# A change to a kernel

A Trainium2 kernel in raw Bass. Each change is traced through the code before it is run; then its result is given, and at the end why.

## The inputs

The reference program's inputs, by name, type and shape:

~~~text
x: float32 [12500, 64]
src: int32 [200000]
dst: int32 [200000]
edge_attr_16: float32 [200000, 16]
edge_attr_32: float32 [200000, 32]
edge_weight: float32 [200000]
L1_gnn_u: float32 [16, 1]
L1_gnn_W1: float32 [97, 128]
L1_gnn_b1: float32 [128]
L1_gnn_W2: float32 [128, 64]
L1_gnn_b2: float32 [64]
L2_gnn_W1: float32 [64, 64]
L2_gnn_b1: float32 [64]
L2_gnn_W2: float32 [64, 64]
L2_gnn_b2: float32 [64]
L3_gnn_W_node: float32 [64, 64]
L3_gnn_W_edge: float32 [16, 4]
L3_gnn_attn_src: float32 [4, 16]
L3_gnn_attn_dst: float32 [4, 16]
L3_gnn_ln_gamma: float32 [64]
L3_gnn_ln_beta: float32 [64]
~~~

## The kernel

This version passes the check below. Parts that the changes do not touch are left out, as marked.

~~~python
import concourse.bass as bass
from concourse import mybir
from contextlib import ExitStack
P = 128
N_NODES, N_EDGES, D = 12500, 200000, 64
KN = -(-N_NODES // P)
NP = KN * P
J = 16
Q = 4
NB = -(-N_EDGES // (P * 2 * J))
L = NB * 2 * J
R = 4
NBLK = 2 * NB
CHUNKS = tuple((c, min(c + P, L)) for c in range(0, L, P))
TURNS, REST = NBLK // R, NBLK % R
EP = P * L
E32, E16, HEADS, HID = 32, 16, 4, 128
HD = D // HEADS
LOW = 128
HIGH = NP // LOW
TW = D + E32 + 1
W01 = D + 2 * E32
W3 = D + HEADS
W3S = D + 2 * HEADS
HS = HD + 1
GT = 4
PARTS = ((0, 28), (28, 56), (56, 84), (84, KN))
# ... lines 28 to 33 left out
ADDED = {
    "state": 2 * NB, "stored0": 16 * NB, "stored1": 16 * NB,
# ... lines 36 to 39 left out
    "onehots": 2 * NB, "onehots_used": 2 * NB, "flag": 1, "flagrow": 1, "chain": (J - 1) * NBLK,
}
PASSES, CONVS = ("src", "c1", "c2", "at"), ("c1", "c2", "at")
ORDER = dict.fromkeys(ADDED, PASSES)
ORDER.update(dict.fromkeys((*(f"gathered{r}" for r in range(R)), "table", "table_out", "chain"),
                           CONVS))
ORDER.update(dict.fromkeys(("onehots", "onehots_used"), ("dst", "src")))
ORDER.update(dict.fromkeys(("flag", "flagrow"), ("dst", "src")))
def upto(stage, name):
    return ORDER[name].index(stage) * ADDED[name]
# ... lines 50 to 63 left out
NORM_STEPS = ("centre", "square", "var", "scale")
# ... lines 65 to 76 left out
class Steps:
# ... lines 78 to 81 left out
    def done(self, ins):
        ins.then_inc(self.sem, 1)
# ... lines 84 to 91 left out
def program(nc, a, out):
    with ExitStack() as ctx:
        def sb(name, shape, dt=f32):
            return ctx.enter_context(nc.sbuf_tensor(name, shape, dt))
        def ps(name, shape):
            return ctx.enter_context(nc.psum_tensor(name, shape, f32))
# ... lines 98 to 102 left out
        adst_at_start = dram("adst_at_start", (EP, HEADS))
# ... lines 104 to 108 left out
        table = {"c1": dram("table_c1", (NP, D)), "c2": dram("table_c2", (NP, D)),
                 "at": dram("table_at", (NP, W3))}
        adst_table = dram("adst_table", (NP, HEADS))
        bound = {(o, w): dram(f"{w}_{o}", (HIGH, LOW)) for o in ("src", "dst") for w in ("start", "end")}
        x = sb("x", [P, KN * D])
        hrows = sb("hrows", [P, KN * W3])
# ... lines 115 to 118 left out
        digits = {(o, w): sb(f"{w}_{o}", [P, L + J], bf16) for o in ("src", "dst") for w in ("hi", "lo")}
        same_dst = sb("same_dst", [P, L])
# ... lines 121 to 130 left out
        conv_rows = hrows[:, KN * HEADS:KN * HEADS + KN * D]
        before = sb("before", [P, P])
        after = sb("after", [P, P])
# ... lines 134 to 138 left out
        nstart = {o: sb(f"nstart_{o}", [P, KN]) for o in ("src", "dst")}
        nend = {o: sb(f"nend_{o}", [P, KN]) for o in ("src", "dst")}
        has = {o: sb(f"has_{o}", [P, KN]) for o in ("src", "dst")}
        end_i = {o: sb(f"end_i_{o}", [P, KN], i32) for o in ("src", "dst")}
# ... lines 143 to 146 left out
        flagrow = {o: sb(f"flagrow_{o}", [P, P]) for o in ("src", "dst")}
# ... lines 148 to 157 left out
        first_end = {o: sb(f"first_end_{o}", [P, 1]) for o in ("src", "dst")}
        fix_from = {o: sb(f"fix_from_{o}", [P, 1], i32) for o in ("src", "dst")}
        fix_to = {o: sb(f"fix_to_{o}", [P, 1], i32) for o in ("src", "dst")}
        fix_tmp = sb("fix_tmp", [P, 2])
        fix_rows = sb("fix_rows", [P, W01])
        fix_exp = sb("fix_exp", [P, 2 * HEADS])
# ... lines 164 to 174 left out
        wedge = sb("wedge", [P, J // 2 * HEADS])
# ... lines 176 to 180 left out
        first_adst = sb("first_adst", [P, HEADS])
# ... lines 182 to 186 left out
        def carve(tensor, parts, dt=f32):
            at, got = 0, {}
            for name, size in parts:
                got[name] = tensor[:, at:at + size]
                at += size
            assert at <= tensor.shape[1], at
            return got
        cut = carve(arena_b, [("onehot", 2 * J * (LOW + HIGH) // 2), *((f"rows{r}", J * TW) for r in range(R)),
# ... lines 195 to 202 left out
        hi_in = [cut[f"hi{h}"].bitcast(bf16)[0:HIGH, :] for h in range(2)]
        early = carve(arena_a, [("zeros", J * D), ("ih", Q * HIGH // 2), ("il", Q * LOW // 2),
                                ("xs0", J * D), ("xs1", J * D), ("xb0", J * D), ("xb1", J * D),
                                ("ids0", J * P), ("ids1", J * P), ("hi_t1", J * P)])
        ranking = carve(hrows, [("snap0", J * LOW), ("snap1", J * LOW), ("hi_t0", J * P)])
# ... lines 208 to 213 left out
        hi_turned = early["hi_t1"].bitcast(bf16)[:, 0:len(CHUNKS) * P]
        zeros = early["zeros"]
        xs = [early[f"xs{h}"].rearrange("p (j f) -> p j f", f=D) for h in range(2)]
        xb = [early[f"xb{h}"].rearrange("p (j f) -> p j f", f=D) for h in range(2)]
        iota_hi = early["ih"].bitcast(bf16).rearrange("p (n t) -> p n t", t=Q)
        iota_lo = early["il"].bitcast(bf16).rearrange("p (n t) -> p n t", t=Q)
        def in_groups(table):
            return table.rearrange("p (g n) t -> p g n t", g=1).to_broadcast([P, J // Q, table.shape[1], Q])
        def spread(digit, n):
            return digit.rearrange("p (g o t) -> p g o t", o=1, t=Q).to_broadcast([P, J // Q, n, Q])
        def one(onehot, k):
            return onehot[:, k // Q, :, k % Q]
        late = carve(hrows, [(f"tb{h}", J * TW) for h in range(R)])
# ... lines 227 to 250 stand in the diff
                S[name] = sem(name)
            return S[name]
        mrep = chunk_max_t[:, 0:W3S]
        work = carve(arena_b, [("t0", GT * P), ("t1", GT * P), ("r0", GT * P), ("r1", GT * P),
                               ("y", PK * D), ("y1", PK * D), ("s", PK * D), ("adst", KN * HEADS), ("e", PK * HEADS)])
        block = ctx.enter_context(nc.Block())
        def by_head(rows3):
            return rows3[:, :, 0:W3].rearrange("p k (c d) -> p k c d", d=HS)
        def slots(name):
            return late[name].rearrange("p (c j) -> p c j", j=J + 1)
        def rows_of(dram_ap, w):
            return dram_ap[0:EP, :].rearrange("(p l) w -> p (l w)", p=P)
        def scattered(n):
# ... lines 264 to 267 left out
        def _(sp):
            src_v = a["src"].rearrange("(p l) -> p l", p=P)
            dst_v = a["dst"].rearrange("(p l) -> p l", p=P)
# ... lines 271 to 282 left out
            sp.dma_start(rows_of(adst_at_start, HEADS).rearrange("p (n z) -> p n z", n=7),
                         bf(zeros[:, 0:L * HEADS // 7], 7)).then_inc(s("zeroed"), 16)
            for g, rows_g in states.items():
# ... lines 286 to 300 left out
            for two in range(2):
                half = slice(two * D, (two + 1) * D)
                sp.dma_start(wc["c1"][half, half], a["L2_W1"]).then_inc(wl, 16)
                sp.dma_start(wc["c2"][half, half], a["L2_W2"]).then_inc(wl, 16)
                sp.dma_start(wc["at"][half, half], a["W_node"]).then_inc(wl, 16)
                sp.dma_start(bc1[half, :], col(a["L2_b1"])).then_inc(wl, 16)
            sp.dma_start(bc2[:, :], rep(a["L2_b2"])).then_inc(wl, 16)
            sp.wait_ge(s("wedge_zero"), 1)
            for j in range(J // 2):
                sp.dma_start(wedge[j * E16:(j + 1) * E16, j * HEADS:(j + 1) * HEADS], a["W_edge"])\
# ... lines 311 to 317 left out
            for to, held in ((ids_rows, ids_turned), (hi_rows, hi_turned)):
                sp.dma_start(to[0:whole, :].rearrange("(c t) p -> t c p", t=P),
                             held[:, 0:whole].rearrange("t (c p) -> t c p", p=P)).then_inc(s("ids_out"), 16)
                sp.dma_start(to[whole:L, :], held[0:rest, whole:whole + P]).then_inc(s("ids_out"), 16)
            for n, o in enumerate(("dst", "src")):
# ... lines 323 to 340 left out
            for n in range(NBLK):
# ... lines 342 to 352 left out
            load_a32(NBLK - 1)
            for n in range(NBLK, NBLK + R):
# ... lines 355 to 363 left out
            def body(i, blocks=R, more=True):
                for h in range(blocks):
                    if more:
                        if later(i) or h >= 2:
                            sp.wait_ge(s("state"), i * R + h - 1)
# ... lines 369 to 371 left out
            def write_src(b, h):
                sp.wait_ge(s("state"), b + 1)
# ... lines 374 to 385 left out
            def write(i, h, g, w):
                sp.wait_ge(s("state"), upto(g, "state") + i * 2 + h + 1)
# ... lines 388 to 394 left out
            for g, w in (("c1", D), ("c2", D), ("at", W3S)):
                tw = W3 if g == "at" else D
                for p in range(len(PARTS)):
                    c0, c1 = columns(p)
                    sp.wait_ge(s("table"), upto(g, "table") + p + 1)
# ... lines 400 to 403 left out
                if g == "at":
                    sp.dma_start(adst_table.rearrange("(p k) w -> p (k w)", p=P), work["adst"])\
                      .then_inc(s("adst_table_out"), 16)
                    sp.wait_ge(s("adst_scattered"), 16 * KN)
                    sp.dma_start(arena_b[:, 0:L * HEADS], rows_of(adst_at_start, HEADS))\
# ... lines 409 to 412 left out
                if g == "at":
                    for n in range(3):
                        load_a16(n)
                    for n in range(NBLK):
                        write(n // 2, n % 2, g, w)
                        if n + 3 < NBLK:
# ... lines 419 to 429 left out
        def _(pool):
# ... lines 431 to 451 left out
            first_ends("dst", dst_i[:, 1:2])
            for n in range(NBLK):
# ... lines 454 to 461 left out
            def node_states(g, w, o):
                for h in range(2):
                    pool.wait_ge(s(f"stored{h}"), upto(g, f"stored{h}") + 16 * NB)
                pool.indirect_dma_start(out=fix_rows[:, 0:w], out_offset=None, in_=states[g],
                                        in_offset=AT(ap=fix_from[o][:, 0:1], axis=0)).then_inc(s("fix_in"), 16)
                pool.wait_ge(s("chunk_end"), upto(g, "chunk_end") + 1)
                pool.wait_ge(s("fixed"), upto(g, "fixed") + 1)
# ... lines 469 to 471 left out
                pool.wait_ge(s("fix_out"), upto(g, "fix_out") + 16)
# ... lines 473 to 483 left out
            for g, w in (("c1", D), ("c2", D), ("at", W3)):
                if g == "at":
                    for p in range(len(PARTS)):
                        pool.wait_ge(s("table"), upto("at", "table") + p + 1)
                        for k in range(*columns(p)):
                            pool.indirect_dma_start(out=adst_at_start, out_offset=AT(ap=start_i[:, k:k + 1], axis=0),
                                                    in_=work["adst"][:, k * HEADS:(k + 1) * HEADS], in_offset=None,
                                                    bounds_check=EP - 1, oob_is_err=False)\
                                .then_inc(s("adst_scattered"), 16)
                    pool.wait_ge(s("adst_table_out"), 16)
                    pool.indirect_dma_start(out=first_adst[:, :], out_offset=None, in_=adst_table,
                                            in_offset=AT(ap=dst_i[:, 1:2], axis=0))\
                        .then_inc(s("first_adst_in"), 16)
# ... lines 497 to 503 stand in the diff
                        pool.indirect_dma_start(out=gb[r][:, k * w:(k + 1) * w], out_offset=None, in_=table[g],
                                                in_offset=AT(ap=src_i[:, n * J + k:n * J + k + 1], axis=0))\
                            .then_inc(s(f"gathered{r}"), 16)
                node_states(g, W3S if g == "at" else D, "dst")
        roots = [0]
        def rstd(act, p):
            c0, c1 = columns(p)
            roots[0] += 1
            act.wait_ge(s("var"), roots[0])
            act.activation(stat2[:, c0:c1], stat2[:, c0:c1], ACT.Sqrt).then_inc(s("root"), 1)
        def turned_act(act, g, p, i):
            n, rows_in, q = turned_size(g, p, i), (3 * E32 if g == "mlp" else P), (FIRST[g, p] + i) % 2
            act.wait_ge(s("turned"), FIRST[g, p] + i + 1)
            to, got = work[f"t{q}"][0:rows_in, 0:n * P], bank[1 + q][0:rows_in, 0:n * P]
            if g == "c2":
                ins = act.activation(to, got, ACT.Relu, bias=bc1[:, 0:1])
            else:
                ins = act.activation(to, got, ACT.Copy)
            ins.then_inc(s("group_t"), 1)
        def hidden_act(act, p, i):
            n, at = groups(p)[i][1], FIRST_MLP["mlp", p] + i
            act.wait_ge(s("mlp_hid"), at + 1)
            act.activation(work[f"r{at % 2}"][:, 0:n * P], bank[3 + at % 2][:, 0:n * P], ACT.Relu, bias=b1[:, 0:1])\
               .then_inc(s("mlp_r"), 1)
        def dense_act(act, g, p):
            for i in range(len(groups(p))):
                turned_act(act, g, p, i)
        def attention_act(act):
            def mask_of(n):
                act.activation(msk[n % 2][:, 0:HEADS * (J + 1)].rearrange("p (c j) -> p c j", j=J + 1)[:, :, 1:J + 1],
                               bf(same_dst[:, n * J:(n + 1) * J], HEADS), ACT.Copy).then_inc(s("at_mask"), 1)
            def edges_turned(n):
                act.wait_ge(s("edges_turned"), n + 1)
                if n >= 2:
                    act.wait_ge(s("edges_scored"), n - 1)
                act.activation(a16t[n % 2], p_turned[n % 2], ACT.Copy).then_inc(s("edges_t"), 1)
            act.wait_ge(s("at_begun"), 1)
            mask_of(0)
            edges_turned(0)
            for n in range(NBLK):
                if n + 1 < NBLK:
                    if n:
                        act.wait_ge(s("at_args"), n)
                    mask_of(n + 1)
# ... lines 548 to 556 stand in the diff
            act.wait_ge(s("at_fix_args"), 1)
            act.activation(fix_exp[:, :], fix_exp[:, :], ACT.Exp).then_inc(s("at_fix_exp"), 1)
        @block.scalar
        def _(act):
            for c, (t0, t1) in enumerate(CHUNKS):
                w = t1 - t0
                act.wait_ge(s("ids_spread"), 2 * c + 1)
                act.activation(ids_turned[0:w, c * P:(c + 1) * P], bank[1 + c % 3][0:w, 0:P], ACT.Copy)\
                    .then_inc(s("ids_copied"), 1)
                act.wait_ge(s("ids_spread"), 2 * c + 2)
                act.activation(hi_turned[0:w, c * P:(c + 1) * P], bank[4 + c % 3][0:w, 0:P], ACT.Copy)\
                    .then_inc(s("ids_copied"), 1)
            act.wait_ge(s("w_loaded"), 16)
            act.activation(decay[:, :], decay[:, :], ACT.Exp, scale=-1.0).then_inc(s("decay_ready"), 1)
            def snapped(n):
                act.wait_ge(s("hist_added"), n + 1)
                for q in range(J // Q):
                    ins = act.activation(snap[n % 2][:, q * Q * LOW:(q + 1) * Q * LOW], hist4[q], ACT.Copy)
                ins.then_inc(s("snap_ready"), 1)
            def hi_t_of(n):
# ... lines 577 to 580 left out
                act.activation(hi_t[n % 2], digit, ACT.Relu, bias=ones[0:HIGH, 0:1], scale=-1.0)\
# ... lines 582 to 584 left out
            for n in range(NBLK):
                if n + 1 < NBLK:
# ... lines 587 to 590 left out
                for k in range(J):
# ... lines 592 to 594 left out
                    ins = act.activation(rows[n % R][:, k, 0:D], xb[n % 2][:, k, :], ACT.Copy, scale=decay[:, t:t + 1])
                ins.then_inc(s("scaled"), 1)
# ... lines 597 to 599 left out
            for g, p in DENSE:
# ... lines 601 to 608 left out
                elif (g, p) == ("c1", len(PARTS) - 2):
# ... lines 610 to 622 left out
        def _(pe):
            for n, o in enumerate(("dst", "src")):
                if n == 0:
                    pe.wait_ge(s("consts"), 1)
                    pe.wait_ge(s("ids_ready"), 1)
                    for c, (t0, t1) in enumerate(CHUNKS):
                        if c >= 3:
                            pe.wait_ge(s("ids_copied"), 2 * (c - 3) + 2)
                        pe.matmul(bank[1 + c % 3][0:t1 - t0, 0:P], src_f[:, t0:t1], ident[:, :], start=True, stop=True,
                                  is_transpose=True).then_inc(s("ids_spread"), 1)
                        pe.matmul(bank[4 + c % 3][0:t1 - t0, 0:P], digits["src", "hi"][:, t0:t1], ident_b[:, :],
# ... lines 634 to 637 left out
                streams = 1 if o == "dst" else J
                if o == "dst":
# ... lines 640 to 643 left out
                def body(i):
                    for h in range(2):
                        pe.wait_ge(s("onehots"), upto(o, "onehots") + i * 2 + h + 1)
                        for k in range(J):
                            last = pe.matmul(hist[k % streams], one(oh_hi[h], k), one(oh_lo[h], k), start=False, stop=False)
                        last.then_inc(s("onehots_used"), 1)
                turns(pe, body)
                if o == "dst":
                    last = pe.matmul(hist[0], zero_b[:, 0:HIGH], zero_b[:, 0:LOW], start=False, stop=True)
                else:
                    for q in range(J // Q):
                        last = pe.matmul(hist4[q], zero_b[:, 0:HIGH], bf(zero_b[:, 0:LOW], Q), start=False, stop=True)
                last.then_inc(s("hist_ready"), 1)
# ... lines 657 to 659 left out
                if o == "dst":
# ... lines 661 to 664 left out
            for q in range(J // Q):
                last = pe.matmul(hist4[q], ident[0:HIGH, 0:HIGH], bases[:, q * Q * LOW:(q + 1) * Q * LOW], start=True,
                                 stop=True)
            last.then_inc(s("hist_added"), 1)
            for n in range(NBLK):
# ... lines 670 to 672 left out
                for k in range(J):
                    last = pe.matmul(hist[k], one(oh_hi[h], k), one(oh_lo[h], k), start=False, stop=True,
                                     skip_group_check=True)
                last.then_inc(s("hist_added"), 1)
                pe.wait_ge(s("hi_t_ready"), n + 1)
                for q in range(J // Q):
                    if n:
                        pe.wait_ge(s("selected"), (n - 1) * (J // Q) + q + 1)
                    for k in range(q * Q, (q + 1) * Q):
                        at = slice(k * P, (k + 1) * P)
                        last = pe.matmul(p_cnt[q][:, k % Q * P:(k % Q + 1) * P], hi_t[h][:, at], snap[h][:, at],
                                         start=True, stop=True)
                    last.then_inc(s("counted"), 1)
            def flagrow_src():
                pe.wait_ge(s("flag"), upto("src", "flag") + 1)
                pe.matmul(p_small[:, 128:256], ones[:, :], diag[:, :], start=True, stop=True)\
                  .then_inc(s("flagrow"), 1)
            def carries(g, w):
                pe.wait_ge(s("chunk_end"), upto(g, "chunk_end") + 1)
# ... lines 692 to 698 left out
                pe.wait_ge(s("carry_t"), upto(g, "carry_t") + 1)
# ... lines 700 to 708 left out
            def turn_group(g, p, i):
# ... lines 710 to 713 left out
                for t in range(n):
                    rows_in = source(g, c0 + t * (1 if g == "mlp" else 2))
                    last = pe.matmul(bank[1 + q][0:rows_in.shape[1], t * P:(t + 1) * P], rows_in, ident[:, :],
                                     start=True, stop=True, is_transpose=True)
                last.then_inc(s("turned"), 1)
            def dense(g, p):
# ... lines 720 to 722 left out
                for i in range(len(groups(p))):
# ... lines 724 to 726 left out
                    if g == "mlp":
                        m = FIRST_MLP[g, p] + i
                        pe.matmul(bank[3 + m % 2][:, 0:n * P], w1[:, :], turned, start=True, stop=True)\
# ... lines 730 to 737 left out
                    for t in range(n):
                        w_out = w.shape[1]
                        last = pe.matmul(bank[5 + at % 2][:, t * w_out:(t + 1) * w_out], turned[:, t * P:(t + 1) * P], w[:, :],
                                         start=True, stop=True)
                    last.then_inc(s("prod"), 1)
# ... lines 743 to 753 left out
            half = J // 2 * E16
            def turn_edges(n):
# ... lines 756 to 759 left out
                for m in range(2):
                    last = pe.matmul(p_turned[h][:, m * P:(m + 1) * P], a16[h][:, m * half:(m + 1) * half], ident[:, :],
                                     start=True, stop=True, is_transpose=True)
                last.then_inc(s("edges_turned"), 1)
            pe.wait_ge(s("at_begun"), 1)
            pe.wait_ge(s("wedge_in"), 16 * (J // 2))
            for n in range(NBLK):
# ... lines 767 to 770 left out
                for m in range(2):
                    last = pe.matmul(p_score[n % 2][:, m * J // 2 * HEADS:(m + 1) * J // 2 * HEADS],
                                     a16t[n % 2][:, m * P:(m + 1) * P], wedge[:, :], start=True, stop=True)
                last.then_inc(s("edges_scored"), 1)
            carries("at", W3S)
        @block.vector
        def _(v):
            chain = [0]
            def link(ins):
                chain[0] += 1
                ins.then_inc(s("v_chain"), 1)
                v.wait_ge(s("v_chain"), chain[0])
# ... lines 783 to 803 left out
            for o, ids in (("dst", dst_i[:, 1:L + 1]), ("src", src_in)):
                link(v.tensor_scalar(t_i, ids, LOW - 1, None, ALU.bitwise_and))
                link(v.tensor_copy(digits[o, "lo"][:, 0:L], t_i))
                link(v.tensor_scalar(t_i, ids, -LOW, None, ALU.bitwise_and))
                link(v.tensor_copy(digits[o, "hi"][:, 0:L], t_i))
                for w in ("hi", "lo"):
                    link(v.memset(digits[o, w][:, L:L + J], 0.0))
# ... lines 811 to 813 left out
            link(v.tensor_tensor(same_dst[:, :], dst_i[:, 1:L + 1], dst_i[:, 0:L], ALU.is_equal))
# ... lines 815 to 832 left out
            def of_dst():
                link(v.tensor_tensor(degree[:, :], nend["dst"][:, :], nstart["dst"][:, :], ALU.subtract))
                link(v.tensor_scalar(degree[:, :], degree[:, :], 1.0, None, ALU.add))
                tell("degree_ready")
                link(v.tensor_scalar(tmpk[:, :], has["dst"][:, :], -NOWHERE, NOWHERE, ALU.mult, ALU.add))
                link(v.tensor_tensor(tmpk[:, :], tmpk[:, :], nstart["dst"][:, :], ALU.add))
# ... lines 839 to 841 left out
                link(v.tensor_tensor(flag[:, :], flag[:, :], same_dst[:, 0:1], ALU.mult))
# ... lines 843 to 845 left out
                v.wait_ge(s("flagrow"), upto("dst", "flagrow") + 1)
                link(v.tensor_copy(flagrow["dst"][:, :], p_small[:, 128:256]))
            for n, o in enumerate(("dst", "src")):
                def body(i):
                    for h in range(2):
                        if later(i):
                            v.wait_ge(s("onehots_used"), upto(o, "onehots_used") + i * 2 + h - 1)
                        elif n:
                            v.wait_ge(s("onehots_used"), NB * 2)
                        at = bass.ds(blk(i, h) * J, J)
                        v.tensor_tensor(oh_hi[h], in_groups(iota_hi), spread(digits[o, "hi"][:, at], HIGH), ALU.is_equal)
                        v.tensor_tensor(oh_lo[h], in_groups(iota_lo), spread(digits[o, "lo"][:, at], LOW), ALU.is_equal)\
# ... lines 858 to 862 left out
                if o == "dst":
# ... lines 864 to 884 left out
                if o == "dst":
                    of_dst()
            def onehots_of(n):
                h, at = n % 2, slice(n * J, (n + 1) * J)
                v.tensor_tensor(oh_hi[h], in_groups(iota_hi), spread(digits["src", "hi"][:, at], HIGH), ALU.is_equal)
                v.tensor_tensor(oh_lo[h], in_groups(iota_lo), spread(digits["src", "lo"][:, at], LOW), ALU.is_equal)\
# ... lines 891 to 895 left out
            def stage_a(n, q):
                h = n % 2
                for k in range(q * Q, (q + 1) * Q):
                    t = n * J + k
                    old = xb[h][:, k - 1, :] if k else xb[1 - h][:, J - 1, :] if n else first_row[:, :]
                    if t:
                        v.wait_ge(s("v_tiles"), t)
                    v.scalar_tensor_tensor(out=xb[h][:, k, :], in0=old, scalar=same_dst[:, t:t + 1],
# ... lines 904 to 927 left out
            for n in range(NBLK + 1):
                if n < NBLK:
# ... lines 930 to 934 left out
                for q in range(J // Q):
                    if n < NBLK:
# ... lines 937 to 941 left out
                if n + 1 < NBLK:
# ... lines 943 to 945 left out
            fix_index("dst", same_dst[:, 0:1])
# ... lines 947 to 952 left out
            WS = D + E32
# ... lines 954 to 957 left out
            def caps(h, step):
                if step == 0:
# ... lines 960 to 962 left out
            for ins in same_src(0, edge_ends[:, 0:1]):
                link(ins)
            link(caps(0, 0))
            link(caps(0, 1))
            def body(i, blocks=R):
                c2.turn(i)
                for h in range(blocks):
# ... lines 970 to 973 left out
                    if later(i) or h:
                        v.wait_ge(s("state"), i * R + h)
                    for k in range(J):
                        new = st[q][:, k * W01:(k + 1) * W01]
                        if k:
                            old = st[q][:, (k - 1) * W01:k * W01]
                        elif not later(i) and h == 0:
                            old = chunk_end[:, :]
                        else:
                            old = st[1 - q][:, (J - 1) * W01:J * W01]
# ... lines 984 to 993 left out
                        xk = c2.done(v.scalar_tensor_tensor(out=new[:, 0:WS], in0=old[:, 0:WS],
# ... lines 995 to 998 left out
                        ins = v.scalar_tensor_tensor(out=new[:, WS:W01], in0=old[:, WS:W01],
                                                     scalar=cap_blk[:, q, k:k + 1],
                                                     in1=tb[h][:, k, D:WS], op0=ALU.min, op1=ALU.max)
                        if k < J - 1:
                            mk = c2.done(ins)
                        else:
                            ins.then_inc(s("state"), 1)
                assert blocks < R or c2.k == c2.per, (c2.k, c2.per)
            turns(v, body, NB * 2 // R)
            body(NB * 2 // R, 2)
            def chunk_ends(g, w):
                v.wait_ge(s("state"), upto(g, "state") + NB * 2)
# ... lines 1011 to 1019 left out
            v.wait_ge(s("flagrow"), upto("src", "flagrow") + 1)
            v.wait_ge(s("end_t"), upto("src", "end_t") + 1)
            link(v.tensor_copy(flagrow["src"][:, :], p_small[:, 128:256]))
# ... lines 1023 to 1031 left out
            v.wait_ge(s("carry"), upto("src", "carry") + 1)
# ... lines 1033 to 1053 left out
            def norm_step(step, p, y3, z3):
                c0, c1 = columns(p)
                s3 = local("s", p)
                mean, var = stat1[:, c0:c1], stat2[:, c0:c1]
                if step == "centre":
                    link(v.tensor_reduce(mean, y3, AX.X, ALU.add))
                    link(v.tensor_scalar(mean, mean, 1.0 / D, None, ALU.mult))
                elif step == "square":
                    link(v.tensor_tensor(z3, y3, bc(mean, D), ALU.subtract))
                    link(v.tensor_tensor(s3, z3, z3, ALU.mult))
                elif step == "var":
                    link(v.tensor_reduce(var, s3, AX.X, ALU.add))
# ... lines 1066 to 1072 left out
            def layer_norm(p, y3, z3):
                for step in NORM_STEPS:
                    norm_step(step, p, y3, z3)
# ... lines 1076 to 1079 left out
            link(v.tensor_tensor(tmpk[:, :], nend["src"][:, :], nstart["src"][:, :], ALU.subtract))
# ... lines 1081 to 1084 left out
            def take_group(g, p, i, to_rows):
                (c0, n), at = groups(p)[i], FIRST[g, p] + i
                v.wait_ge(s("prod"), at + 1)
                to_rows(c0, n, bank[5 + at % 2][:, 0:n * D]).then_inc(s("out_read"), 1)
# ... lines 1089 to 1105 left out
            def in_heads(c0, n, prod):
                to = hrows[:, c0 * W3:(c0 + n) * W3].rearrange("p (t c) -> p t c", c=W3)
                return v.tensor_copy(by_head(to)[:, :, :, 0:HD], prod.rearrange("p (t c d) -> p t c d", c=HEADS, d=HD))
# ... lines 1109 to 1117 left out
            def after_mlp(p, step):
                y3 = local("y1" if p % 2 else "y", p)
                if step == "centre":
                    link(v.tensor_tensor(y3, y3, part(x, p), ALU.add))
                norm_step(step, p, y3, part(x, p))
                if step == "scale":
                    tell("rows_made")
            def beside_takes(steps, g, p, to_rows):
                for i in range(max(len(steps), len(groups(p)))):
                    if i < len(steps):
                        do, p_of, step = steps[i]
                        do(p_of, step)
# ... lines 1130 to 1132 left out
            def before_mlp(p, step):
                norm_step(step, p, part(x, p), part(x, p))
            last = len(PARTS) - 1
            from_src(0)
            for p in range(len(PARTS)):
                steps = [(after_mlp, p - 1, step) for step in NORM_STEPS if p]
                steps += [(before_mlp, p, step) for step in NORM_STEPS]
                beside_takes(steps, "mlp", p, add_bias(p))
                if p < last:
                    from_src(p + 1)
                    if p:
                        take("c1", p - 1, by_dinv)
                        tell("table")
                else:
                    beside_takes([(after_mlp, p, step) for step in NORM_STEPS], "c1", p - 1, by_dinv)
# ... lines 1148 to 1201 stand in the diff
                for n in range(NBLK):
                    h, r = n % 2, n % R
                    if n >= 2:
                        v.wait_ge(s(f"stored{h}"), upto(g, f"stored{h}") + 16 * (n // 2))
                    if n:
                        v.wait_ge(s("state"), upto(g, "state") + n)
                    v.wait_ge(s(f"gathered{r}"), upto(g, f"gathered{r}") + (n // R + 1) * (16 * J))
                    for k in range(J):
                        if k:
                            old = st[h][:, (k - 1) * D:k * D]
                            v.wait_ge(s("chain"), chained)
                        elif n == 0:
                            old = chunk_end[:, 0:D]
                        else:
                            old = st[1 - h][:, (J - 1) * D:J * D]
                        e = n * J + k
                        ins = v.scalar_tensor_tensor(out=st[h][:, k * D:(k + 1) * D], in0=old,
                                                     scalar=same_dst[:, e:e + 1],
                                                     in1=gb[r][:, k * D:(k + 1) * D], op0=ALU.mult, op1=ALU.add)
                        if k < J - 1:
                            ins.then_inc(s("chain"), 1)
                            chained += 1
                        else:
                            ins.then_inc(s("state"), 1)
                assert chained == upto(g, "chain") + ADDED["chain"]
                chunk_ends(g, D)
                tell("chunk_end")
                v.wait_ge(s("end_t"), upto(g, "end_t") + 1)
                link(v.tensor_tensor_scan(chunk_in_t[0:D, 1:P + 1], flagrow["dst"][0:D, :], p_small[0:D, 0:P], 0.0,
                                          ALU.mult, ALU.add))
                tell("carry_t")
                v.wait_ge(s("carry"), upto(g, "carry") + 1)
                link(v.tensor_copy(chunk_in[:, 0:D], p_small[:, 384:384 + D]))
                v.wait_ge(s("fix_in"), upto(g, "fix_in") + 16)
                link(v.tensor_tensor(fix_rows[:, 0:D], fix_rows[:, 0:D], chunk_in[:, 0:D], ALU.add))
                tell("fixed")
            def conv_nodes(g, p):
                nodes_in(g, p)
# ... lines 1240 to 1251 stand in the diff
                conv_nodes("c1", p)
                tell("rows_made")
                take("c2", p, by_dinv)
                tell("table")
            conv("c2")
            v.wait_ge(s("table_out"), upto("at", "table_out"))
            for p in range(len(PARTS)):
                conv_nodes("c2", p)
                xp, rows3 = part(x, p), part(conv_rows, p)
                link(v.tensor_tensor(rows3, rows3, every(bc2, p), ALU.add))
                link(v.scalar_tensor_tensor(out=xp, in0=rows3, scalar=0.0, in1=xp, op0=ALU.max, op1=ALU.add))
                layer_norm(p, xp, xp)
                tell("rows_made")
                take("at", p, in_heads)
                rows3 = part(hrows, p, W3)
                pr = local("s", p)
                pr4 = pr.rearrange("p k (c d) -> p k c d", d=HD)
                for wv, to in ((asrc_w, by_head(rows3)[:, :, :, HD]), (adst_w, part(work["adst"], p, HEADS))):
                    wv_all = wv[:, :].rearrange("p (o c d) -> p o c d", o=1, c=HEADS).to_broadcast(pr4.shape)
                    link(v.tensor_tensor(pr4, by_head(rows3)[:, :, :, 0:HD], wv_all, ALU.mult))
                    link(v.tensor_reduce(to, pr4, AX.X, ALU.add))
                tell("table")
            v.wait_ge(s("adst_in"), 16)
            v.wait_ge(s("first_adst_in"), 16)
            adst = arena_b[:, 0:L * HEADS]
            adst_h = adst.rearrange("p (l c) -> p c l", c=HEADS)
            for hd in range(HEADS):
                link(v.tensor_tensor_scan(adst_h[:, hd, :], same_dst[:, :], adst_h[:, hd, :],
                                          first_adst[:, hd:hd + 1], ALU.mult, ALU.add))
            link(v.memset(late["mx"], 0.0))
            for h in range(2):
# ... lines 1283 to 1309 stand in the diff
                    v.wait_ge(s("at_mask"), n + 1)
                    v.tensor_tensor_scan(late["fw"], msk[h][:, 0:slot_count], late["lk"], 0.0, ALU.mult, ALU.max)\
                        .then_inc(s("score"), 1)
                elif step == 5:
                    v.wait_ge(s("score"), n * 5 + 4)
                    v.tensor_tensor_scan(late["mx"][:, ::-1], msk[h][:, 1:slot_count + 1][:, ::-1],
                                         late["fw"][:, ::-1], 0.0, ALU.mult, ALU.max).then_inc(s("score"), 1)
                elif step == 6:
                    v.wait_ge(s("score"), n * 5 + 5)
# ... lines 1319 to 1346 stand in the diff
            tell("chunk_end")
            v.wait_ge(s("end_t"), upto("at", "end_t") + 2)
            fr = flagrow["dst"][0:W3S, :]
            pm, psum_t = p_small[0:W3S, 256:384], p_small[0:W3S, 0:P]
            mo = chunk_max_t[0:W3S, :]
            t1, t2 = chunk_t1[0:W3S, :], chunk_t2[0:W3S, :]
            link(v.memset(chunk_max_t[:, 0:1], 0.0))
            link(v.tensor_tensor_scan(mo[:, 1:P + 1], fr, pm, 0.0, ALU.mult, ALU.max))
            link(v.tensor_tensor(t1, fr, mo[:, 0:P], ALU.mult))
            link(v.tensor_tensor(t1, t1, mo[:, 1:P + 1], ALU.subtract))
            link(v.tensor_tensor(t2, pm, mo[:, 1:P + 1], ALU.subtract))
            tell("at_chunk_args")
            v.wait_ge(s("at_chunk_exp"), 2)
# ... lines 1360 to 1363 left out
            v.wait_ge(s("carry"), upto("at", "carry") + 2)
            link(v.tensor_copy(chunk_in[:, 0:W3], p_small[:, 384:384 + W3]))
            link(v.tensor_copy(chunk_in[:, W3:W3S], p_small[:, W3:W3S]))
            v.wait_ge(s("fix_in"), upto("at", "fix_in") + 16)
            e_state, e_carry = fix_exp[:, 0:HEADS], fix_exp[:, HEADS:2 * HEADS]
            link(v.tensor_tensor(chunk_end[:, 0:HEADS], fix_rows[:, W3:W3S], chunk_in[:, W3:W3S], ALU.max))
            link(v.tensor_tensor(e_state, fix_rows[:, W3:W3S], chunk_end[:, 0:HEADS], ALU.subtract))
            link(v.tensor_tensor(e_carry, chunk_in[:, W3:W3S], chunk_end[:, 0:HEADS], ALU.subtract))
            tell("at_fix_args")
            v.wait_ge(s("at_fix_exp"), 1)
            for t, e in ((fix_rows, e_state), (chunk_in, e_carry)):
                sums = t[:, 0:W3].rearrange("p (c d) -> p c d", d=HS)
                link(v.tensor_tensor(sums, sums, bc(e, HS), ALU.mult))
            link(v.tensor_tensor(fix_rows[:, 0:W3], fix_rows[:, 0:W3], chunk_in[:, 0:W3], ALU.add))
            tell("fixed")
            for p in range(len(PARTS)):
                nodes_in("at", p)
                got, y, xp = gathered(W3S, p), local("y", p), part(x, p)
                inv = local("e", p, HEADS)
                link(v.tensor_scalar(inv, by_head(got)[:, :, :, HD], 1e-8, None, ALU.add))
                link(v.reciprocal(inv, inv))
                sums = by_head(got)[:, :, :, 0:HD]
                inv4 = inv.rearrange("p k (c o) -> p k c o", o=1).to_broadcast(sums.shape)
                link(v.tensor_tensor(sums, sums, inv4, ALU.mult))
                link(v.tensor_tensor(y.rearrange("p k (c d) -> p k c d", d=HD), sums,
                                     by_head(part(hrows, p, W3))[:, :, :, 0:HD], ALU.add))
# ... lines 1390 to 1395 left out
_NAMES = {
    "x": "x", "src": "src", "dst": "dst", "a16": "edge_attr_16", "a32": "edge_attr_32", "w": "edge_weight",
# ... lines 1398 to 1402 left out
def kernel(**inputs):
# ... lines 1404 to 1408 left out
    for short, name in _NAMES.items():
        v = np.asarray(inputs[name])
        rows_padded = {"x": NP, "src": EP, "dst": EP, "a16": EP, "a32": EP, "w": EP}.get(short)
        if rows_padded:
            full = np.full((rows_padded,) + v.shape[1:], N_NODES if short in ("src", "dst") else 0, v.dtype)
# ... lines 1414 to 1422 left out
~~~

## The check

Each version is built for the chip and then run in the instruction-level simulator with its race detector on. The run must end, and the outputs must be finite and agree with the reference within bounds. A version can fail by a data race, a semaphore race, a deadlock, NaN or inf, wrong values, a read of memory that it has not written, or a refusal by the build. The simulator fills memory that was never written with NaN and refuses most reads of bytes that still belong to an earlier tile. The race detector takes semaphore waits and drains, with what follows from them, as order. Queue order serves between TensorE's matmuls and transposes, except in the row-tile case below; on another engine it does not order a compute instruction's write after an earlier compute instruction's read, whatever the distance. It also counts as data races, when nothing orders them, two engines on one PSUM bank and 32-partition quadrant, reads included; two matmuls from different row tiles of one tiling mode into one bank and quadrant; and two Pool instructions in which different Q7 cores both read or both write the same 16 partitions, the cores being counted from each operand's start partition. A wait on an engine's compute instruction covers its earlier compute instructions. Most reads of SBUF or PSUM bytes last written under another tensor's name are refused, padding included.

## Change 1, to the kernel above

~~~diff
--- before.py
+++ after.py
@@ -227,24 +227,25 @@
         tb = [late[f"tb{h}"].rearrange("p (j f) -> p j f", f=TW) for h in range(R)]
         late = carve(arena_a, [("st0", J * W01), ("st1", J * W01), *((f"g{r}", J * W3) for r in range(R)),
                                ("a16_0", J * E16), ("a16_1", J * E16), ("a16t0", J * E16), ("a16t1", J * E16),
-                               ("sc0", J * HEADS), ("sc1", J * HEADS), ("lk", HEADS * (J + 1)),
-                               ("fw", HEADS * (J + 1)), ("mx", HEADS * (J + 1)), ("df", HEADS * (J + 1)),
-                               ("ex", HEADS * (J + 1)), ("msk0", HEADS * (J + 1) + 1),
+                               ("sc", J * HEADS), ("mx", HEADS * (J + 1)), ("df", HEADS * (J + 1)), ("msk0", HEADS * (J + 1) + 1),
                                ("msk1", HEADS * (J + 1) + 1), ("tmp", W3)])
         st = [late[f"st{h}"] for h in range(2)]
         gb = [late[f"g{r}"] for r in range(R)]
         msk = [late[f"msk{h}"] for h in range(2)]
-        run = {2 ** level: digits[o, w][:, :].bitcast(f32)[:, 0:NBLK * J // 2].rearrange("p (n k) -> p n k", k=J // 2)
-               for level, (o, w) in ((1, ("dst", "hi")), (2, ("dst", "lo")), (3, ("src", "hi")))}
         a16 = [late[f"a16_{h}"] for h in range(2)]
         a16t = [late[f"a16t{h}"] for h in range(2)]
-        bank = [ps(f"bank{n}", [P, 512]) for n in range(8)]
+        banks = ps("banks", [P, 8 * 512])
+        bank = [banks[:, n * 512:(n + 1) * 512] for n in range(8)]
         hist4 = [bank[q][0:HIGH, :] for q in range(J // Q)]
         hist = [hist4[k // Q][:, k % Q * LOW:(k % Q + 1) * LOW] for k in range(J)]
         p_cnt = [bank[J // Q + q] for q in range(J // Q)]
         p_small = bank[7]
         p_turned = [bank[1 + h][:, 0:J * E16] for h in range(2)]
-        p_score = [bank[3 + h][:, 0:J * HEADS] for h in range(2)]
+        p_score = [bank[3 + 4 * h][:, 0:J * HEADS] for h in range(2)]
+        late |= carve(bank[0], [("ex", HEADS * (J + 1))])
+        late |= carve(banks[:, 4 * 512:7 * 512], [("raw", J * W3), ("scp", J * HEADS), ("scq", J * HEADS),
+                                                  ("lk", HEADS * (J + 1)), ("fw", HEADS * (J + 1))])
+        weighed_rows = late["raw"].rearrange("p (j w) -> p j w", w=W3)
         S = {}
         def s(name):
             if name not in S:
@@ -497,7 +498,9 @@
                 pool.wait_ge(s("table_out"), upto(g, "table_out") + 16 * len(PARTS))
                 pool.wait_ge(s("src_held"), 16)
                 for n in range(NBLK):
-                    if n >= R:
+                    if n >= R and g == "at":
+                        pool.wait_ge(s("weighed"), n - R + 1)
+                    elif n >= R:
                         pool.wait_ge(s("state"), upto(g, "state") + n - R + 1)
                     r = n % R
                     for k in range(J):
@@ -548,9 +551,6 @@
                     edges_turned(n + 1)
                 act.wait_ge(s("at_args"), n + 1)
                 act.activation(late["ex"], late["df"], ACT.Exp).then_inc(s("at_exp"), 1)
-                g3 = gb[n % R].rearrange("p (j w) -> p j w", w=W3)
-                act.activation(by_head(g3)[:, :, :, HD], slots("df")[:, :, 1:J + 1].rearrange("p c j -> p j c"),
-                               ACT.Exp).then_inc(s("at_exp"), 1)
             act.wait_ge(s("at_chunk_args"), 1)
             act.activation(chunk_t1[0:W3S, :], chunk_t1[0:W3S, :], ACT.Exp).then_inc(s("at_chunk_exp"), 1)
             act.activation(chunk_t2[0:W3S, :], chunk_t2[0:W3S, :], ACT.Exp).then_inc(s("at_chunk_exp"), 1)
@@ -1148,54 +1148,6 @@
                     tell("table")
             take("c1", last, by_dinv)
             tell("table")
-            halves_joined = {"first": 0, "second": 0}
-            def sums_of(n, raw, carried, made, scored=None):
-                e, half = n * J, J // 2
-                def join(k, old, scalar, first):
-                    return v.scalar_tensor_tensor(out=made[:, k, :], in0=old, scalar=scalar, in1=raw[:, k, :] if first else made[:, k, :],
-                                                  op0=ALU.mult, op1=ALU.add)
-                def joined(which, ins):
-                    halves_joined[which] += 1
-                    ins.then_inc(s(f"joined_{which}"), 1)
-                def after_half(which):
-                    v.wait_ge(s(f"joined_{which}"), halves_joined[which])
-                def pairs(ks):
-                    for k in ks:
-                        last = join(k, raw[:, k - 1, :], same_dst[:, e + k:e + k + 1], True)
-                    return last
-                def level(span, ks):
-                    for k in ks:
-                        if k // span % 2:
-                            last = join(k, made[:, k // span * span - 1, :],
-                                        run[span][:, n, k // (2 * span) * span + k % span:][:, 0:1], k % span == 0)
-                    return last
-                def score(step):
-                    if scored:
-                        score_step(scored, step)
-                first, second = range(half), range(half, J)
-                joined("first", join(0, carried, same_dst[:, e:e + 1], True))
-                joined("second", pairs(range(half + 1, J, 2)))
-                pairs(range(3, half, 2))
-                score(1)
-                after_half("first")
-                joined("first", join(1, made[:, 0, :], same_dst[:, e + 1:e + 2], True))
-                after_half("second")
-                joined("second", level(2, second))
-                score(2)
-                after_half("first")
-                joined("first", level(2, first))
-                after_half("second")
-                joined("second", level(4, second))
-                score(3)
-                after_half("first")
-                joined("first", level(4, first))
-                score(4)
-                after_half("second")
-                after_half("first")
-                level(half, range(half, half + 4))
-                score(5)
-                level(half, range(half + 4, J)).then_inc(s("state"), 1)
-                score(6)
             def conv(g):
                 link(v.memset(chunk_end[:, :], 0.0))
                 chained = upto(g, "chain")
@@ -1240,12 +1192,6 @@
                 rows3 = part(conv_rows, p)
                 link(v.tensor_tensor(rows3, gathered(D, p), rows3, ALU.add))
                 link(v.tensor_tensor(rows3, rows3, per_node(dinv, p, D), ALU.mult))
-            for span, product in run.items():
-                uppers = same_dst[:, :].rearrange("p (m two k) -> p m two k", two=2, k=span)[:, :, 1, :]
-                to = product.rearrange("p n (m k) -> p (n m) k", k=span)
-                link(v.tensor_copy(to, uppers))
-                for k in range(1, span):
-                    link(v.tensor_tensor(to[:, :, k], to[:, :, k], to[:, :, k - 1], ALU.mult))
             conv("c1")
             v.wait_ge(s("table_out"), upto("c2", "table_out"))
             for p in range(len(PARTS)):
@@ -1283,27 +1229,27 @@
                 link(v.memset(msk[h], 0.0))
             tell("at_begun")
             link(v.memset(chunk_end[:, :], 0.0))
-            lk, mx, df = slots("lk"), slots("mx"), slots("df")
-            of_edges = [slots(w)[:, :, 1:J + 1].rearrange("p c j -> p j c") for w in ("lk", "mx", "ex")]
-            lk_e, mx_e, ex_e = of_edges
+            lk, mx = slots("lk"), slots("mx")
+            lk_e, mx_e, ex_e = [slots(w)[:, :, 1:J + 1].rearrange("p c j -> p j c") for w in ("lk", "mx", "ex")]
             slot_count = HEADS * (J + 1)
             def score_step(n, step):
                 h, r = n % 2, n % R
-                sc3 = late[f"sc{h}"].rearrange("p (j c) -> p j c", c=HEADS)
+                sc, scp, scq = [late[w].rearrange("p (j c) -> p j c", c=HEADS) for w in ("sc", "scp", "scq")]
                 g3 = gb[r].rearrange("p (j w) -> p j w", w=W3)
                 if step == 0:
                     v.wait_ge(s("edges_scored"), n + 1)
-                    v.tensor_tensor(late[f"sc{h}"], p_score[h], adst[:, n * J * HEADS:(n + 1) * J * HEADS], ALU.add)\
+                    v.tensor_tensor(late["scp"], p_score[h], adst[:, n * J * HEADS:(n + 1) * J * HEADS], ALU.add)\
                         .then_inc(s("scores_read"), 1)
                 elif step == 1:
                     v.tensor_copy(lk[:, :, 0:1], mx[:, :, J:J + 1]).then_inc(s("score"), 1)
                 elif step == 2:
                     v.wait_ge(s("scores_read"), n + 1)
                     v.wait_ge(s(f"gathered{r}"), upto("at", f"gathered{r}") + (n // R + 1) * (16 * J))
-                    v.tensor_tensor(sc3, sc3, by_head(g3)[:, :, :, HD], ALU.add).then_inc(s("score"), 1)
+                    v.tensor_tensor(sc, scp, by_head(g3)[:, :, :, HD], ALU.add)
+                    v.tensor_tensor(scq, scp, by_head(g3)[:, :, :, HD], ALU.add).then_inc(s("score"), 1)
                 elif step == 3:
                     v.wait_ge(s("score"), n * 5 + 2)
-                    v.scalar_tensor_tensor(out=lk_e, in0=sc3, scalar=0.2, in1=sc3, op0=ALU.mult, op1=ALU.max)\
+                    v.scalar_tensor_tensor(out=lk_e, in0=scq, scalar=0.2, in1=sc, op0=ALU.mult, op1=ALU.max)\
                         .then_inc(s("score"), 1)
                 elif step == 4:
                     v.wait_ge(s("score"), n * 5 + 3)
@@ -1319,28 +1265,43 @@
                     v.tensor_tensor(late["df"], late["lk"], late["mx"], ALU.subtract).then_inc(s("at_args"), 1)
             for step in range(7):
                 score_step(0, step)
+            chained = upto("at", "chain")
             for n in range(NBLK):
-                h, r = n % 2, n % R
+                h, r, e = n % 2, n % R, n * J
                 g3 = gb[r].rearrange("p (j w) -> p j w", w=W3)
                 s3 = st[h][:, 0:J * W3S].rearrange("p (j w) -> p j w", w=W3S)
                 ahead = n + 1 < NBLK
                 if n >= 2:
                     v.wait_ge(s(f"stored{h}"), upto("at", f"stored{h}") + 16 * (n // 2))
                 v.tensor_copy(s3[:, :, W3:W3S], mx_e)
-                v.wait_ge(s("at_exp"), n * 2 + 2)
+                v.wait_ge(s("at_exp"), n + 1)
                 carried = chunk_end[:, 0:W3] if n == 0 else st[1 - h][:, (J - 1) * W3S:(J - 1) * W3S + W3]
                 if n:
                     v.wait_ge(s("state"), upto("at", "state") + n)
                 v.tensor_tensor(late["tmp"].rearrange("p (c d) -> p c d", d=HS),
                                 carried.rearrange("p (c d) -> p c d", d=HS),
                                 slots("ex")[:, :, 0:1].to_broadcast([P, HEADS, HS]), ALU.mult)
-                hview = by_head(g3)[:, :, :, 0:HD]
-                v.tensor_tensor(hview, hview, ex_e.rearrange("p j (c o) -> p j c o", o=1)
+                v.tensor_copy(by_head(weighed_rows)[:, :, :, HD], ex_e)
+                v.tensor_tensor(by_head(weighed_rows)[:, :, :, 0:HD], by_head(g3)[:, :, :, 0:HD],
+                                ex_e.rearrange("p j (c o) -> p j c o", o=1)
                                 .to_broadcast([P, J, HEADS, HD]), ALU.mult).then_inc(s("weighed"), 1)
                 if ahead:
                     score_step(n + 1, 0)
                 v.wait_ge(s("weighed"), n + 1)
-                sums_of(n, g3, late["tmp"], s3[:, :, 0:W3], n + 1 if ahead else None)
+                for k in range(J):
+                    if k:
+                        v.wait_ge(s("chain"), chained)
+                    ins = v.scalar_tensor_tensor(out=s3[:, k, 0:W3], in0=s3[:, k - 1, 0:W3] if k else late["tmp"],
+                                                 scalar=same_dst[:, e + k:e + k + 1], in1=weighed_rows[:, k, :],
+                                                 op0=ALU.mult, op1=ALU.add)
+                    if k < J - 1:
+                        ins.then_inc(s("chain"), 1)
+                        chained += 1
+                    else:
+                        ins.then_inc(s("state"), 1)
+                    if ahead and k % 2 and k < 12:
+                        score_step(n + 1, k // 2 + 1)
+            assert chained == upto("at", "chain") + ADDED["chain"]
             chunk_ends("at", W3S)
             link(v.tensor_copy(mrep[:, 0:W3].rearrange("p (c d) -> p c d", d=HS), bc(chunk_end[:, W3:W3S], HS)))
             link(v.tensor_copy(mrep[:, W3:W3S], chunk_end[:, W3:W3S]))
~~~

### Trace

1. Hunks in order.
- Buffers: `sc0/sc1` become one `sc`. `lk`, `fw`, `ex` leave arena_a and `run` goes. One PSUM tensor `banks` [P, 4096] replaces eight, and `bank[n]` is a view. `p_score` moves from banks 3/4 to 3/7. `ex` goes to bank 0; `raw`, `scp`, `scq`, `lk`, `fw` go to banks 4 to 6.
- Pool: for "at", the gather into `gb[r]` waits on `weighed`, not `state`.
- ACT: the second Exp into `g3` goes, so `at_exp` gets one increment per block.
- Vector: `sums_of`, its `joined_*` semaphores and the `run` products go.
- Vector: the score steps use `scp`, `scq`, `sc`. The block loop writes `weighed_rows` and runs 16 chained joins on `chain`/`state`.

2. Sizes. J=16, W3=68, HEADS=4. `raw` covers 0..1088, `scp` to 1152, `scq` to 1216, `lk` to 1284, `fw` to 1352, under 1536. From column 2048, `raw` lies in banks 4, 5 and the first 64 columns of 6; the small ones are all in bank 6. `ex` is 68 columns of bank 0. The whole tensor is 16 KiB per partition, all of PSUM, as eight banks of 512 were. Arena_a only shrinks: 4096+4352+1024 = 9472, then 64+68+68+69+69+68 ends at 9878, where the old layout ended later, so `carve` asserts nothing. `late |=` runs in `program` itself, so the closures see the new names.

3. Is each operand legal? The Trainium skill's PSUM page says a VectorE instruction may take one PSUM tensor input, a second reading as zeros.
- Step 0: `p_score` PSUM, `adst` SBUF.
- Step 2, twice: `scp` PSUM, `g3` SBUF.
- Step 3: `in0=scq` PSUM, `in1=sc` SBUF. The duplicate `sc` is what keeps this legal.
- Step 4: `msk` SBUF, `lk` PSUM. Step 5: `msk`, `fw` PSUM. Step 6: `lk` PSUM, `mx` SBUF.
- `tmp`: `carried` SBUF, `ex` PSUM. Weighing: `g3` SBUF, `ex_e` PSUM. The copy has one input. The joins: `in0` is `s3` or `tmp` in SBUF, `in1` is `weighed_rows` in PSUM.
All are fp32, which meets the write rule. No Pool or DMA operand is among them: stores read `st`, gathers write `gb`.

4. Does a Vector access across a bank edge matter? Row 7 of `raw` is columns 476..544 and crosses 512. The one-bank limit is stated for a matmul output; the SBUF page reports VectorE patterns reaching the next bank of the same partition. Matmul outputs here stay in single `bank[n]` views. The single name `banks` also means bytes once written as histogram or product are not read under another tensor's name.

5. Bank sharing in the attention loop. PE writes 1, 2 (turned), 3, 7 (scores). ACT reads 1, 2 and writes 0. Vector reads 3, 7, 0 and uses 4 to 6. Shared pairs are PE/ACT on 1, 2, unchanged; PE/Vector on 3, 7; ACT/Vector on 0. For scores, step 0(n) waits `edges_scored` n+1. The PE wait before reuse is in lines 767 to 770, left out; the parity of the two buffers is unchanged, so that wait covers what it did.

6. Bank 7 is also `p_small`. Could PE write `p_score[1]` while c2's carry is being read? Vector's `link(v.tensor_copy(chunk_in[:, 0:D], p_small[:, 384:384 + D]))` completes before `tell("at_begun")`, and PE waits `at_begun`. At the far end, `carries("at", W3S)` waits `chunk_end`, told after Vector's step 0(97) read bank 7. Closed.

7. First writes of banks 4 to 6 and 0. PE's dense products in banks 5/6 are waited through `prod` and read by Vector work, counted on `out_read`, before `at_begun`. ACT's bank 4 reads feed `mlp_r`, then PE, then `prod`. Bank 0 served the histogram, long ordered. `ex` is first written by ACT after `at_args` 1. No overlap remains.

8. Bank 0 by hand. ACT iteration 0 waits `at_args` 1 (step 6(0)) and writes `ex`; `at_exp`=1. Vector block 0 waits `at_exp` 1, reads `ex` for `tmp`, the copy and the weighing, then reaches step 6(1) at k=11, raising `at_args` to 2. ACT writes `ex` for block 1 after that, covering all three reads. Joins 12..15 do not touch bank 0. Block 50 waits `at_exp` 51, block 97 waits 98, and ACT gives 98 in all. `df`: step 6(n+1) writes after `at_exp` n+1, so ACT's read of `df` is over.

9. Score steps. `score` rises once in each of steps 1 to 5, because only step 2's second instruction increments. For n=1: 6, 7, 8, 9, 10; step 3 waits 7, step 4 waits 8, step 5 waits 9, step 6 waits 10. Waiting 7 also covers the first instruction, which wrote `sc`. The schedule `k % 2 and k < 12` gives k=1,3,5,7,9,11, steps 1..6, each once.

10. Can single buffers be overwritten under a Vector read not waited for? `scp`: step 0(n+1) follows step 2(n), waited at step 3(n). `sc`/`scq`: rewritten in step 2(n+1), after step 3(n) was waited in step 4(n). `lk` slot 0: step 1(n+1) follows step 6(n)'s read, ordered through `at_args`, ACT, `at_exp` n+1. `fw`: step 5(n) is waited in step 6(n). `mx`: the copy of `mx_e` into `s3` carries no increment, but step 5(n+1) waits `score` 5(n+1)+4, a later instruction's increment, which covers it. All closed.

11. `raw` and `tmp`. Block n waits `state` n before writing them, and that increment is join 15 of block n-1, covering all its joins. The read follows `v.wait_ge(s("weighed"), n + 1)`, fired by the weighing, which covers `tmp` and the HD column copy. Columns 0..HD-1 and HD of every head are written, so no unwritten `raw` element is read.

12. Joins. `chained` starts at 2·15·98 = 2940. Join 0 of block 0 gives 2941, join 1 waits 2941, join 15 waits 2955 and raises `state`. The end is 2940+1470 = 4410, as the assert wants. `s3[:, k-1]` is therefore always complete when read. `st[h]`: stores are covered by `stored{h}`. The unwaited `s3` copy writes columns 68..72, while the earlier `carried` read took 0..68 of that buffer.

13. Pool. Gather n=4 into `gb[0]` waits `weighed` 1. Block 0's weighing is the last reader of `g3`, since the joins now read PSUM, and step 2(0) precedes it. Gather 97 waits `weighed` 94, block 93's. Step 2(n) consumes its `gathered{r}` wait before `weighed` n+1, so no later increment can meet it early. No cycle: step 2(n+1) in block n needs gather n+1, which needs `weighed` n-2. ACT iteration n gives mask n+1 and turned edges n+1 before it waits `at_args` n+1, which block n-1 gave.

14. Values. The HD column is `ex` at slots 1..16, the same exp(df) the removed ACT call wrote. The serial recurrence same_dst·prev + row equals the doubling tree it replaces, and `tmp` carries slot 0's factor. `run` is referenced only in the removed code.

15. Weighing: no fault found. The riskiest new access is ACT's rewrite of single `ex` in bank 0 against Vector's reads, closed by `act.wait_ge(s("at_args"), n + 1)`. The remaining doubt is a builder limit on Vector operands spanning banks. The forecast is that it passes.

Verdict before the run: it passes the check (chance of passing: 88 in 100).

### Result

The version passed the check. It also gave the right result on a Trainium2 chip.

## Why change 1 passed

A near version failed with a data race:

~~~text
PsumBankConflict: PSUM bank conflict (core 0): DVE READ(banks) and the earlier Activation WRITE(banks) both use PSUM bank 0, partitions 0-31, and nothing orders them: the earlier instruction is Activation instruction #2325 and engine DVE is only synchronized with Activation instructions through #2324.
Prior Instruction I-25911 : ACT Activation out=[dt.float32@banks_set+398:[[4096, 128], [17, 4], [1, 16]]] in=[dt.float32@same_dst_set+16:[[1568, 128], [0, 4], [1, 16]], 0, 1, 0] func=ActivationFunctionType.Copy  update:S[at_mask]++1
[cut]
~~~

From that version to this one (the hunks that bear on the fault; 4 others are left out):

~~~diff
--- before.py
+++ after.py
@@ -228,8 +228,9 @@
         late = carve(arena_a, [("st0", J * W01), ("st1", J * W01), *((f"g{r}", J * W3) for r in range(R)),
                                ("a16_0", J * E16), ("a16_1", J * E16), ("a16t0", J * E16), ("a16t1", J * E16),
-                               ("sc0", J * HEADS), ("sc1", J * HEADS), ("lk", HEADS * (J + 1)),
-                               ("fw", HEADS * (J + 1)), ("df", HEADS * (J + 1)), ("tmp", W3)])
+                               ("sc", J * HEADS), ("mx", HEADS * (J + 1)), ("df", HEADS * (J + 1)), ("msk0", HEADS * (J + 1) + 1),
+                               ("msk1", HEADS * (J + 1) + 1), ("tmp", W3)])
         st = [late[f"st{h}"] for h in range(2)]
         gb = [late[f"g{r}"] for r in range(R)]
+        msk = [late[f"msk{h}"] for h in range(2)]
         a16 = [late[f"a16_{h}"] for h in range(2)]
         a16t = [late[f"a16t{h}"] for h in range(2)]
@@ -241,9 +242,9 @@
         p_small = bank[7]
         p_turned = [bank[1 + h][:, 0:J * E16] for h in range(2)]
-        p_score = [bank[3][:, h * 256:h * 256 + J * HEADS] for h in range(2)]
-        weighed_rows = banks[:, 4 * 512:4 * 512 + J * W3].rearrange("p (j w) -> p j w", w=W3)
-        late |= carve(bank[0], [("scp0", J * HEADS), ("scp1", J * HEADS), ("sl", J * HEADS), ("mx", HEADS * (J + 1)),
-                                ("ex", HEADS * (J + 1)), ("msk0", HEADS * (J + 1) + 1), ("msk1", HEADS * (J + 1) + 1)])
-        msk = [late[f"msk{h}"] for h in range(2)]
+        p_score = [bank[3 + 4 * h][:, 0:J * HEADS] for h in range(2)]
+        late |= carve(bank[0], [("ex", HEADS * (J + 1))])
+        late |= carve(banks[:, 4 * 512:7 * 512], [("raw", J * W3), ("scp", J * HEADS), ("scq", J * HEADS),
+                                                  ("lk", HEADS * (J + 1)), ("fw", HEADS * (J + 1))])
+        weighed_rows = late["raw"].rearrange("p (j w) -> p j w", w=W3)
         S = {}
         def s(name):
~~~

In the attention loop `ex` is the one buffer that ACT and Vector share in bank 0: `late |= carve(bank[0], [("ex", HEADS * (J + 1))])`. ACT rewrites it only after `act.wait_ge(s("at_args"), n + 1)`. For block n+1 that count comes from `score_step(n + 1, 6)` at k=11. By then Vector has passed `v.wait_ge(s("weighed"), n + 1)`, which covers all three reads of `ex`. Vector reads the new `ex` after `v.wait_ge(s("at_exp"), n + 1)`.

The near version also carved `scp0`, `scp1`, `sl`, `mx`, `msk0` and `msk1` from bank 0. The offset 398 in the message is `msk1` (start 397) plus one, and `same_dst_set+16` is n=1, so the write is `mask_of(1)`. In the printed loop, `mask_of(n + 1)` has no `at_args` wait at n=0. The racing Vector read of bank 0 is not identified by the printed part of the message, which says only that Vector is ordered through ACT's #2324 and not through the mask write, #2325.

The deciding rule comes from the message and the PSUM page: two engines may not touch one bank and quadrant unordered, even at different bytes. Here `msk` sits in SBUF, so an early mask write meets no bank.

The trace in hindsight. The forecast was right. Step 8 decided it, by following `ex` through `at_args`, `at_exp` and `weighed`; step 5 had narrowed the ACT/Vector sharing to bank 0. Recounted: `fw` ends at 1352, arena_a at 9878, the chain runs from 2940 to 4410, gather 97 waits `weighed` 94. Step 5 rested on the left-out PE wait before score reuse, and step 7's "long ordered" for bank 0 on left-out lines. The result settles both in the simulator, and also the doubt in step 15 about Vector operands that cross banks: the build took them and the chip run was right.

To carry over. When per-block buffers move into PSUM, list per bank every engine that touches it, and order each cross-engine pair even where the bytes differ. A producer allowed to run ahead, like `mask_of(n + 1)`, must not write into a bank the other engine is reading.
